# A change to a kernel

A Trainium2 kernel in raw Bass. Each change is traced through the code before it is run; then its result is given, and at the end why.

## The inputs

The reference program's inputs, by name, type and shape:

~~~text
L0_attn_a_x: float32 [8, 512, 256]
L0_attn_a_Wq: float32 [256, 256]
L0_attn_a_Wk: float32 [256, 256]
L0_attn_a_Wv: float32 [256, 256]
L0_attn_a_Wo: float32 [256, 256]
L0_attn_a_Wbeta: float32 [16, 256]
L0_attn_a_rms_weight: float32 [256]
L0_attn_b_wq: float32 [256, 256]
L0_attn_b_bq: float32 [256]
L0_attn_b_wk: float32 [256, 256]
L0_attn_b_bk: float32 [256]
L0_attn_b_wv: float32 [256, 256]
L0_attn_b_bv: float32 [256]
L0_attn_b_wo: float32 [256, 256]
L0_attn_b_bo: float32 [256]
L0_ffn_W_exp: float32 [256, 1024]
L0_ffn_b_exp: float32 [1024]
L0_ffn_up_weights: float32 [10, 512, 2, 2]
L0_ffn_up_bias: float32 [1024]
L0_ffn_down_weights: float32 [10, 512, 2, 2]
L0_ffn_W_con: float32 [1024, 256]
L0_ffn_b_con: float32 [256]
L0_ffn_down_bias: float32 [256]
L1_attn_a_log_dt: float32 [256]
L1_attn_a_log_A_real: float32 [256, 32]
L1_attn_a_A_imag: float32 [256, 32]
L1_attn_a_C_real: float32 [256, 32]
L1_attn_a_C_imag: float32 [256, 32]
L1_attn_a_W: float32 [256, 256]
L1_attn_a_b: float32 [256]
L1_attn_b_W_in: float32 [256, 1288]
L1_attn_b_conv_w: float32 [768, 4]
L1_attn_b_conv_b: float32 [768]
L1_attn_b_dt_bias: float32 [8]
L1_attn_b_A_log: float32 [8]
L1_attn_b_norm_w: float32 [512]
L1_attn_b_W_out: float32 [512, 256]
L1_ffn_weight: float32 [256, 256]
L1_ffn_gate_w: float32 [8, 256]
L1_ffn_lora_U: float32 [8, 16, 256]
L1_ffn_lora_V: float32 [8, 256, 16]
~~~

## The kernel

This version passes the check below. Parts that the changes do not touch are left out, as marked.

~~~python
from contextlib import ExitStack
import concourse.bass as bass
from concourse import mybir
ALU = mybir.AluOpType
ACT = mybir.ActivationFunctionType
F32 = mybir.dt.float32
F32R = mybir.dt.float32r
AX = mybir.AxisListType
P = 128
B, S, D = 8, 512, 256
TPB = S // P
NT = B * TPB
KD = D // P
# ... lines 14 to 16 left out
class Core:
    def __init__(self, nc, ctx):
        self.nc, self.ctx, self.sems = nc, ctx, []
# ... lines 20 to 35 left out
    def sbuf(self, name, shape, ctx=None):
        return (ctx or self.ctx).enter_context(self.nc.sbuf_tensor(name, shape, F32))
    def halves(self, name, shape, ctx=None):
        return (ctx or self.ctx).enter_context(self.nc.sbuf_tensor(name, shape, F32R))
    def psum(self, name, shape, ctx=None):
        return (ctx or self.ctx).enter_context(self.nc.psum_tensor(name, shape, F32))
    def sem(self, name, ctx=None):
        handle = self.nc.alloc_semaphore(name)
        self.sems.append(handle)
        return handle
# ... lines 46 to 54 left out
        self.core = core
# ... lines 56 to 59 left out
        core = self.core
# ... lines 61 to 63 left out
        core = self.core
# ... lines 65 to 74 left out
def row_scales(nc, core, tag, aggregated=False, load=None):
    with ExitStack() as ctx:
        scales = RowScales(core, tag, ctx)
        block = ctx.enter_context(nc.Block())
        if load is not None:
# ... lines 80 to 88 left out
class Butterfly:
# ... lines 90 to 96 left out
        self.loaded = core.sem("bf_loaded")
# ... lines 98 to 124 left out
    def run(self, nc, pool):
# ... lines 126 to 135 left out
        for n in range(2 * NSTAGE):
            up = n < NSTAGE
            rows = [self.up[:, 0, :], self.up[:, 1, :], self.up_b[:, 0, :]] if up else [
# ... lines 139 to 141 left out
            for r, row in enumerate(rows):
# ... lines 143 to 149 left out
                if n + 2 < 2 * NSTAGE and r == len(rows) - 1:
# ... lines 151 to 158 left out
def ffn_prepare(nc, core, bf, up_bias, b_con, down_bias):
    with ExitStack() as ctx:
        bias_in = core.sbuf("fp_bias_in", [P, 2, D], ctx)
        psT = [core.psum(f"fp_psT{i}", [P, 512], ctx) for i in range(2)]
        psB = core.psum("fp_psB", [P, 512], ctx)
        loaded = core.sem("fp_loaded")
# ... lines 165 to 169 left out
        NH = HID // P
# ... lines 171 to 176 left out
        def _(pe):
            for g in range(NH // 2):
                if g >= 2:
                    pe.wait_ge(ev_done, g - 1)
                for m in range(2):
                    for k in range(KD):
                        last = nc.tensor.transpose(
                            psT[g % 2][:, (m * KD + k) * P:(m * KD + k + 1) * P],
                            bf.down_t[:, k, (2 * g + m) * P:(2 * g + m + 1) * P], core.ident[:])
                last.then_inc(tr_done, 1)
            for m in range(NH):
                last = nc.tensor.matmul(psB[:, m:m + 1], bf.up_b[0:1, 0, m * P:(m + 1) * P],
# ... lines 189 to 191 left out
        def _(dve):
            for g in range(NH // 2):
                dve.wait_ge(tr_done, g + 1)
                nc.vector.tensor_copy(bf.down[:, 2 * g:2 * g + 2, :],
                                      psT[g % 2][:].rearrange("p (m d) -> p m d", m=2)).then_inc(ev_done, 1)
            dve.wait_ge(row_done, 1)
            dve.wait_ge(ub_in, 16)
            nc.vector.tensor_tensor(bf.bias_h[:], bf.bias_h[:], psB[:, 0:NH], ALU.add)
            dve.wait_ge(loaded, 32)
            nc.vector.tensor_tensor(bf.bias_y[:], bias_in[:, 0, :], bias_in[:, 1, :], ALU.add)
class FeedForward:
    NH = HID // P
    RING = 4
    TWICE = 8
    def __init__(self, nc, core, bf, tag, tile, h_lo, psT, psH, psY, back=()):
        self.nc, self.core, self.bf, self.back = nc, core, bf, back
        self.shared = len(psT) == 1
        self.psT, self.psH, self.psY = psT + psY[1:] if self.shared else psT, psH, psY
        NH = self.NH
# ... lines 211 to 214 left out
        self.x_hi = tile("x_hi", [P, KD, S], F32R)
        self.x_lo = tile("x_lo", [P, KD, S], F32R)
        self.h = tile("h", [P, self.RING, S], F32)
        self.h_hi = tile("h_hi", [P, NH, S], F32R)
        self.h_lo = nc.alloc_sbuf_tensor_at(f"{tag}_h_lo", [P, NH, S], F32R, offset=h_lo)
        sem = lambda n: core.sem(f"{tag}_{n}")
        self.xn_done, self.xb_done, self.tr_done = sem("xn_done"), sem("xb_done"), sem("tr_done")
        self.x_hi_done, self.x_lo_done = sem("x_hi_done"), sem("x_lo_done")
# ... lines 223 to 228 left out
    def tensor(self, pe, between):
        nc, psT, psH, psY, NH = self.nc, self.psT, self.psH, self.psY, self.NH
        def turn(b):
            for k in range(KD):
                if b:
                    pe.wait_ge(self.x_lo_done, KD * (b - 1) + k + 1)
                if self.shared and b >= 2 and k == 1:
                    pe.wait_ge(self.x_done, TPB * (b - 1))
                for j in range(TPB):
                    if k == 0:
                        pe.wait_ge(self.xn_done, TPB * b + j + 1)
                    last = nc.tensor.transpose(psT[k][:, j * P:(j + 1) * P], self.xn[:, j, k * P:(k + 1) * P],
                                               self.core.ident[:])
                last.then_inc(self.tr_done, 1)
        def expand(b, m):
            if NH * b + m >= 2:
                pe.wait_ge(self.h_done, NH * b + m - 1)
            cols = slice(m * P, (m + 1) * P)
            for k in range(KD):
                first, end = k == 0, k == KD - 1
                nc.tensor.matmul(psH[m % 2], self.up_hi[:, k, cols], self.x_hi[:, k, :], start=first, stop=False)
                nc.tensor.matmul(psH[m % 2], self.up_hi[:, k, cols], self.x_lo[:, k, :], start=False, stop=False)
                last = nc.tensor.matmul(psH[m % 2], self.up_lo[:, k, cols], self.x_hi[:, k, :], start=False, stop=end)
            last.then_inc(self.h_ps, 1)
        def contract(b, j):
            if TPB * b + j >= 2:
                pe.wait_ge(self.x_done, TPB * b + j - 1)
            if self.shared and j == 1 and b + 1 < B:
                pe.wait_ge(self.x_lo_done, KD * (b + 2))
            rows = slice(j * P, (j + 1) * P)
            for m in range(NH):
# ... lines 260 to 262 left out
                nc.tensor.matmul(y, self.h_hi[:, m, rows], self.down[:, m, 0, :], start=(m == 0), stop=False)
                nc.tensor.matmul(y, self.h_hi[:, m, rows], self.down[:, m, 1, :], start=False, stop=False)
                last = nc.tensor.matmul(y, self.h_lo[:, m, rows], self.down[:, m, 0, :], start=False, stop=(m == NH - 1))
# ... lines 266 to 268 left out
        for b in range(B):
            pe.wait_ge(self.x_lo_done, KD * (b + 1))
# ... lines 271 to 279 left out
    def scalar(self, act, between):
        nc, core, psT, psH, NH = self.nc, self.core, self.psT, self.psH, self.NH
        def normalize(b, j):
# ... lines 283 to 285 left out
            nc.scalar.activation(self.xn[:, j, :], core.X[:, t, :], ACT.Identity, bias=core.shift[:, t:t + 1],
                                 scale=core.rstd[:, t:t + 1]).then_inc(self.xn_done, 1)
        def take_turned(b):
            for k in range(KD):
# ... lines 290 to 292 left out
                nc.scalar.activation(self.x_hi[:, k, :], psT[k], ACT.Identity).then_inc(self.x_hi_done, 1)
# ... lines 294 to 313 left out
    def vector(self, dve, between, after_rows=lambda b, j: None):
        nc, core, bf, psT, psY, NH = self.nc, self.core, self.bf, self.psT, self.psY, self.NH
        tt = nc.vector.tensor_tensor
        def split_up(k):
            nc.vector.tensor_copy(self.up_hi[:, k, :], bf.up[:, k, :]).then_inc(self.up_hi_done, 1)
            dve.wait_ge(self.up_hi_done, k + 1)
            tt(self.up_lo[:, k, :], bf.up[:, k, :], self.up_hi[:, k, :], ALU.subtract).then_inc(self.up_done, 1)
        def split_down(n):
            half = slice(n * NH // 2, (n + 1) * NH // 2)
            nc.vector.tensor_copy(self.down[:, half, 0, :], bf.down[:, half, :]).then_inc(self.down_hi_done, 1)
            dve.wait_ge(self.down_hi_done, n + 1)
            tt(self.down[:, half, 1, :], bf.down[:, half, :], self.down[:, half, 0, :],
               ALU.subtract).then_inc(self.down_done, 1)
        def rest_of_turned(b):
            for k in range(KD):
                dve.wait_ge(self.x_hi_done, KD * b + k + 1)
                tt(self.x_lo[:, k, :], psT[k], self.x_hi[:, k, :], ALU.subtract).then_inc(self.x_lo_done, 1)
        def parts_of_hidden(b, m):
# ... lines 332 to 336 left out
            tt(self.h_lo[:, m, :], self.h[:, n % self.RING, :], self.h_hi[:, m, :],
               ALU.subtract).then_inc(self.h_lo_done, 1)
# ... lines 339 to 347 left out
        for loaded in self.back[0:1]:
# ... lines 349 to 352 left out
        for loaded in self.back[1:2]:
# ... lines 354 to 372 left out
def ffn_stage(nc, core, bf, tag, beside):
    with ExitStack() as ctx:
# ... lines 375 to 378 left out
        beside.allocate(core, ctx)
        block = ctx.enter_context(nc.Block())
        @block.sync
        def _(sp):
            beside.load(sp)
        @block.tensor
        def _(pe):
            ffn.tensor(pe, lambda b, m: beside.tensor(nc, pe, b, m))
        @block.scalar
        def _(act):
            ffn.scalar(act, lambda b: beside.scalar(nc, act, b))
            beside.move_taps(nc, act)
        @block.vector
        def _(dve):
            ffn.vector(dve, lambda b, m: beside.vector(nc, dve, b, 0) if m == FeedForward.NH else None,
                       lambda b, j: beside.vector(nc, dve, b, j + 1))
E_LORA, R_LORA = 8, 16
class MixtureWeights:
    def __init__(self, nc, core):
        ER = E_LORA * R_LORA
# ... lines 399 to 405 stand in the diff
        sp.dma_start(self.tg[:, :, ER:], gate_t.rearrange("(k p) n -> p k n", p=P)).then_inc(self.loaded, 16)
        sp.dma_start(self.base[:], weight_t.rearrange("(k p) n -> p k n", p=P)).then_inc(self.loaded, 16)
        sp.dma_start(self.v[:], v).then_inc(self.loaded, 16)
def mixture_stage(nc, core, mx, tag, beside=None, out=None):
    with ExitStack() as ctx:
        ER = E_LORA * R_LORA
# ... lines 412 to 422 stand in the diff
        sem = lambda n: core.sem(f"{tag}_{n}", ctx)
        xn_done, tr_done, xnT_done, tg_ps, b_ps, max_done, shifted, exp_done = (
            sem("xn_done"), sem("tr_done"), sem("xnT_done"), sem("tg_ps"), sem("b_ps"), sem("max_done"),
            sem("shifted"), sem("exp_done"))
# ... lines 427 to 432 stand in the diff
            @block.sync
            def _(sp):
                beside.load(sp)
        if out is not None:
            @block.sync
            def _(sp):
                to = out.rearrange("b (t p) d -> p (b t) d", p=P)
                for n in range(2 * B):
                    sp.wait_ge(x_done, n + 1)
                    sp.dma_start(to[:, 2 * n:2 * n + 2, :], core.X[:, 2 * n:2 * n + 2, :]).then_inc(stored, 16)
                sp.wait_ge(stored, 16 * 2 * B)
        @block.scalar
        def _(act):
            def normalize(b):
                if b:
                    act.wait_ge(tr_done, KD * b)
                for j in range(TPB):
                    t = TPB * b + j
                    nc.scalar.activation(xn[:, j, :], core.X[:, t, :], ACT.Identity, bias=core.shift[:, t:t + 1],
                                         scale=core.rstd[:, t:t + 1]).then_inc(xn_done, 1)
            def copy_turned(b):
                for k in range(KD):
# ... lines 455 to 462 stand in the diff
                act.wait_ge(shifted, b + 1)
                nc.scalar.activation(gate[:], gate[:], ACT.Exp).then_inc(exp_done, 1)
                if b + 1 < B:
                    copy_turned(b + 1)
                if b + 2 < B:
                    normalize(b + 2)
# ... lines 469 to 483 stand in the diff
                        last = nc.tensor.transpose(psT[k][:, j * P:(j + 1) * P],
                                                   xn[:, j, k * P:(k + 1) * P], core.ident[:])
                    last.then_inc(tr_done, 1)
            def gates(b):
                pe.wait_ge(xnT_done, KD * (b + 1))
                if b:
                    pe.wait_ge(tg_done, 2 * b)
                for j in range(TPB):
                    for k in range(KD):
                        last = nc.tensor.matmul(pair[:, j // 2, j % 2, :], xnT[:, b % 2, k, j * P:(j + 1) * P],
                                                mx.tg[:, k, :], start=(k == 0), stop=(k == KD - 1))
                last.then_inc(tg_ps, 1)
# ... lines 496 to 518 stand in the diff
            turn(0)
            for b in range(B + 1):
                if b < B:
                    gates(b)
                if b:
                    low_rank(b - 1)
                if b + 1 < B:
                    turn(b + 1)
                if b < B:
                    base(b)
                    turn_gated(b)
        @block.vector
        def _(dve):
            def add_rows(b, h):
                t = TPB * b + 2 * h
                dve.wait_ge(y_ps, 2 * b + h + 1)
                dve.wait_ge(xn_done, TPB * (b + 1))
                nc.vector.tensor_tensor(core.X[:, t:t + 2, :], psB[:, b % 2, h], core.X[:, t:t + 2, :],
                                        ALU.add).then_inc(x_done, 1)
            def statistics(b):
                if out is not None:
                    return
                for j in range(TPB):
                    dve.wait_ge(x_done, 2 * b + j // 2 + 1)
                    nc.vector.bn_stats(core.bn[:, TPB * b + j, :], core.X[:, TPB * b + j, :]).then_inc(bn_done, 1)
# ... lines 544 to 549 stand in the diff
                nc.vector.tensor_reduce(gmax[:], pair[:, :, :, ER:], AX.X, ALU.max).then_inc(max_done, 1)
                dve.wait_ge(max_done, b + 1)
                if b:
                    dve.wait_ge(tg_done, 2 * b)
                nc.vector.tensor_tensor(gate[:], pair[:, :, :, ER:], spread(gmax[:], [P, 2, 2, G], 3),
                                        ALU.subtract).then_inc(shifted, 1)
                if b:
                    add_rows(b - 1, 0)
                dve.wait_ge(exp_done, b + 1)
                nc.vector.tensor_reduce(gsum[:], gate4, AX.X, ALU.add).then_inc(sum_done, 1)
                dve.wait_ge(sum_done, b + 1)
                nc.vector.reciprocal(gsum[:], gsum[:]).then_inc(inv_done, 1)
                dve.wait_ge(inv_done, b + 1)
                nc.vector.scalar_tensor_tensor(gate4, gate4, 1.0 / R_LORA, spread(gsum[:], [P, TPB, G], 2),
                                               ALU.mult, ALU.mult).then_inc(gate_done, 1)
                dve.wait_ge(gate_done, b + 1)
                if b:
                    dve.wait_ge(tgT_ps, b)
                for h in range(2):
                    nc.vector.tensor_tensor(
# ... lines 570 to 578 stand in the diff
NMODE = 32
CPT = P // NMODE
NMT = D // CPT
NJ = 32
NI = S // NJ
NF = S // P
HB = S // 2
NFT = HB // P
ROUND = 1.5 * 2.0 ** 23
PI = 3.141592653589793
class LongConv:
    def __init__(self, nc, core, ctx, sources):
        self.sources = sources
        self.fwd = core.sbuf("lc_fwd", [P, TPB, S], ctx)
        self.fwd_in, self.loaded = core.sem("lc_fwd_in"), core.sem("lc_loaded")
# ... lines 594 to 606 left out
class ConvTaps:
# ... lines 608 to 626 left out
        self.loaded = core.sem("ck_loaded")
# ... lines 628 to 635 left out
    def tensor(self, nc, pe, b, m):
# ... lines 637 to 642 left out
        for t in range(m * per, (m + 1) * per):
            strip = slice(t % TPB * NJ, (t % TPB + 1) * NJ)
# ... lines 645 to 649 left out
    def move_taps(self, nc, act):
# ... lines 651 to 653 left out
        for q in range(TPB):
            for r in range(TPB):
                nc.scalar.activation(to[r * NJ:(r + 1) * NJ, q], taps[q * NJ:(q + 1) * NJ, r],
                                     ACT.Identity).then_inc(self.kT_done, 1)
# ... lines 658 to 663 left out
    def spread_taps(self, nc, act, q):
        f = (self.f_re, self.f_im)[q]
        to = self.fm[:, q].rearrange("p t (i c) -> p t i c", c=CPT)
        for c in range(CPT):
            nc.scalar.activation(to[:, :, :, c], f[:], ACT.Identity, scale=self.chan[:, c:c + 1]).then_inc(self.act_n, 1)
# ... lines 669 to 703 left out
    def vector(self, nc, dve, b, j):
# ... lines 705 to 712 left out
        half = lambda u: slice(u * HALF, (u + 1) * HALF)
# ... lines 714 to 719 left out
        def cmul(o_re, o_im, a_re, a_im, b_re, b_im, s0, s1):
            step(tt(s0, a_re, b_re, ALU.mult))
            step(tt(s1, a_im, b_im, ALU.mult))
            step(tt(o_re, s0, s1, ALU.subtract))
# ... lines 724 to 727 left out
        if at == (0, 3):
# ... lines 729 to 735 left out
            step(tt(FR, TURN, RN, ALU.subtract))
# ... lines 737 to 746 left out
        if at == (1, 4):
            step(tt(f[:, 0, :], f[:, 0, :], f[:, 2, :], ALU.subtract))
# ... lines 749 to 753 left out
        if b == 2 and j > 2:
            step(tt(g_im[:, half(j - 3)], g_im[:, half(j - 3)], g_re[:, half(j - 3)], ALU.subtract))
# ... lines 756 to 780 left out
        if at == (4, 2):
            step(tt(self.f_re[:], f3[0], f3[1], ALU.subtract))
# ... lines 783 to 786 left out
        if at == (5, 0):
            step(stt(self.f_im[:], f3[0], -1.0, f3[1], ALU.mult, ALU.subtract))
# ... lines 789 to 837 left out
def conv_stage(nc, core, lc, tag):
    with ExitStack() as ctx:
# ... lines 840 to 844 left out
        g = core.sbuf(f"{tag}_g", [P, 2, 2, KD, S], ctx)
# ... lines 846 to 848 left out
        sem = lambda n: core.sem(f"{tag}_{n}", ctx)
# ... lines 850 to 856 left out
        def _(act):
            def normalize(i):
                if i >= 2:
                    act.wait_ge(f_ps, 4 * (i - 1))
                for k in range(TPB):
                    for b in range(2):
                        t = (i * 2 + b) * TPB + k
                        nc.scalar.activation(xn[:, i % 2, k, b, :], core.X[:, t, :], ACT.Identity,
# ... lines 865 to 921 left out
        def _(pool):
            def add(out, a, b):
                return nc.gpsimd.tensor_tensor(out, a, b, ALU.add)
            for i in range(PAIRS):
                for s, (ft, blk) in enumerate(steps):
                    halves = lambda q: prod[:, s % 2, q].rearrange("p r c b d -> p r c (b d)")
# ... lines 928 to 930 left out
                    if blk == 0:
                        add(y[:, i % 2, 0, ft], halves(0)[:, :, 0], halves(0)[:, :, 1]).then_inc(y_done, 2)
                        add(y[:, i % 2, 1, ft], halves(1)[:, :, 0], halves(1)[:, :, 1]).then_inc(part_done, 1)
                    else:
                        add(part[:], halves(0)[:, :, 0], halves(0)[:, :, 1]).then_inc(part_done, 1)
# ... lines 936 to 979 left out
def conv_constants():
# ... lines 981 to 983 left out
    turn = np.pi * (((2 * f + 1) * l) % (2 * S)) / S
# ... lines 985 to 989 left out
NH = 16
HD = D // NH
# ... lines 992 to 1000 left out
def distance_attention_stage(nc, core, bf, tag, wq, wk, bq, bk, wv, bv, wo, bo, sel):
    with ExitStack() as ctx:
        sbf = lambda n, s: core.sbuf(f"{tag}_{n}", s, ctx)
        sb16 = lambda n, s: ctx.enter_context(nc.sbuf_tensor(f"{tag}_{n}", s, BF16))
        parts_d = nc.dram_tensor(f"{tag}_parts_dram", [B * 2 * KD * 3, P, S], BF16).ap()
        lens_d = nc.dram_tensor(f"{tag}_lens_dram", [B, 3, 2 * NH, S], BF16).ap()
# ... lines 1007 to 1013 left out
        sq = bf.up[:].rearrange("p k (a s) -> p (k a) s", s=S)
        xn = bf.up[:, 0, :].rearrange("p (j d) -> p j d", d=D)
        oT = bf.down[:].rearrange("p (g two) d -> p g (two d)", two=2)
        xnT = sbf("xnT", [P, KD, S])
        raw = sbf("raw", [P, S])
        rest = sbf("rest", [P, S])
        parts = sb16("parts", [P, 2, 3, S])
        lens = sb16("lens", [P, 3, S])
        stack = sb16("stack", [P, 2, 2, HPT, S])
        va = sbf("va", [P, 2, TPB, NH * VW + PAD - VW])
        at_dist = nc.sbuf_base
        dist = sbf("dist", [P, 2, HPT, TPB, S])
        mq = sbf("mq", [P, 2, HPT, TPB])
        at_weights = nc.sbuf_base
        pT = sbf("pT", [P, HPT, 2, 2, S])
# ... lines 1029 to 1032 left out
        psT = core.psum(f"{tag}_psT", [P, 2, 2, 512], ctx)
        psO = core.psum(f"{tag}_psO", [P, 512], ctx)
        free = dist[:, 1].rearrange("p i q s -> p (i q s)")
        sq0 = free[:, 0:2 * KD * S].rearrange("p (k s) -> p k s", s=S)
        xn0 = free[:, 2 * KD * S:2 * KD * S + TPB * D].rearrange("p (j d) -> p j d", d=D)
        word, half = 4, HPT * TPB * S * 4
        at_rows = at_dist + half + (2 * KD * S + TPB * D) * word
        places = {"up_hi": at_weights, "up_lo": at_weights + KD * HID * word, "down": at_weights + 2 * KD * HID * word,
                  "h_hi": at_dist, "h_lo": at_dist + half // 2, "xn": at_rows, "x_hi": at_rows + TPB * D * word,
                  "x_lo": at_rows + (TPB * D + KD * S) * word, "h": at_rows + (TPB * D + 2 * KD * S) * word}
        tile = lambda n, shape, dtype: nc.alloc_sbuf_tensor_at(f"f1_{n}", shape, dtype, offset=places[n])
        ffn = FeedForward(nc, core, bf, "f1", tile, places["h_lo"], [psO[:]], [psT[:, 0, n, :] for n in range(2)],
                          [psT[:, 1, n, :] for n in range(2)])
        sem = lambda n: core.sem(f"{tag}_{n}", ctx)
        loaded, va_set, nbq_done = sem("loaded"), sem("va_set"), sem("nbq_done")
# ... lines 1048 to 1085 left out
        end_banks = ring + [psT[:, n // 2, n % 2, :] for n in range(4)]
        def at(b, per, c):
            r, k = b
            return k * per + c if r is None else r * (2 * per) + (k * per + c)
        def reach(eng, semaphore, value):
            if type(value) is not int or value > 0:
# ... lines 1092 to 1096 left out
        def past(b):
            return None if b[0] is None and b[1] == 0 else ago(b, 1)
        def nth(b, use):
            if b is None:
# ... lines 1101 to 1103 left out
            if b[0] is None and b[1] == 0:
                return len(PRO) + FIRST[use]
            if b[0] is None and b[1] == B - 1:
                return (B - 1) * LOOP + TO_FULL + LAST[use]
            return at(b, LOOP, TO_FULL + FULL[use])
        def bank(b, use):
            if b == "end":
                return end_banks[END[use] % 7]
            if b is None or b[0] is None:
# ... lines 1113 to 1121 left out
        def _(sp):
# ... lines 1123 to 1145 left out
            def load(b, g):
                u, half = g % 2, slice(g % 2 * P // 2, (g % 2 + 1) * P // 2)
# ... lines 1148 to 1193 left out
        def _(pe):
# ... lines 1195 to 1205 left out
            def turn_block(b, g, u):
# ... lines 1207 to 1210 left out
                for kb in range(2):
                    for q in range(TPB):
                        k = 2 * f + kb
                        last = turn(psT[:, u % 2, kb, q * P:(q + 1) * P],
# ... lines 1215 to 1228 left out
            def turn_rows(b, own, k):
# ... lines 1230 to 1232 left out
                for j in range(TPB):
                    rows = (xn0 if b is None else xn)[:, j, k * P:(k + 1) * P]
                    last = turn(to[:, j * P:(j + 1) * P], rows, core.ident[:])
                last.then_inc(ring_in, 1)
            def project(b, p):
                to = fill(b, ("pj", p))
                pe.wait_ge(ring_out, nth(b, ("trx", KD - 1)) + 1)
                for k in range(KD):
                    last = mm(to[:], wqk[:, p // KD, k, (p % KD) * P:(p % KD + 1) * P], xnT[:, k, :],
                              start=(k == 0), stop=(k == KD - 1))
                last.then_inc(ring_in, 1)
            def lengths(b, own):
                to = fill(b, ("len",))
                pe.wait_ge(sq_done, at(own, NPR, NPR))
                for p in range(NPR):
                    squares = (sq0 if b is None else sq)[:, p, :]
                    last = mm(to[p * PAD:(p + 1) * PAD, :], sel_sb[:, p, :], squares, start=True, stop=True)
                last.then_inc(ring_in, 1)
            def project_v(b, j):
                to = fill(b, ("v", j))
                for k in range(KD):
                    last = mm(to[:, 0:D], xnT[:, k, j * P:(j + 1) * P], wv_sb[:, k, :],
# ... lines 1255 to 1405 left out
        def _(act):
            a = nc.scalar.activation
            def normalise(b):
                core.apart(act)
                for j in range(TPB):
                    t = at(b, TPB, j)
                    a((xn0 if b[0] is None and b[1] == 0 else xn)[:, j, :], core.X[:, t, :], ACT.Identity, bias=core.shift[:, bass.ds(t, 1)],
# ... lines 1413 to 1419 left out
            def weights(b, g, u):
# ... lines 1421 to 1423 left out
                a(pT[:, u // 2, u % 2], psT[:, u % 2], ACT.Exp).then_inc(exp_done, 1)
# ... lines 1425 to 1453 left out
        def _(pool):
# ... lines 1455 to 1464 left out
            def finish_split(b, own, p):
                pool.wait_ge(ring_out, nth(b, ("pj", p)) + 1)
                core.behind(pool)
                nc.gpsimd.tensor_tensor((sq0 if b is None else sq)[:, p, :], raw[:], raw[:],
# ... lines 1469 to 1474 left out
                nc.gpsimd.tensor_tensor(parts[:, p % 2, 2, :], rest[:], parts[:, p % 2, 1, :],
                                        ALU.subtract).then_inc(split_done, 1)
# ... lines 1477 to 1506 left out
        def _(dve):
# ... lines 1508 to 1525 left out
            def take_rows(b, k):
                ps = drain(b, ("trx", k))
                copy(xnT[:, k, :], ps[:]).then_inc(ring_out, 1)
            def take_projection(b, own, p):
# ... lines 1530 to 1540 left out
                tt(rest[:], raw[:], parts[:, p % 2, 0, :], ALU.subtract).then_inc(rest_done, 1)
            def first_length(b, own):
# ... lines 1543 to 1547 left out
                tt(r, ps, lens[:, 0, :], ALU.subtract).then_inc(ring_out, 1)
            def other_lengths(b, own):
# ... lines 1550 to 1553 left out
                tt(lens[:, 2, :], r, lens[:, 1, :], ALU.subtract).then_inc(len_done, 1)
# ... lines 1555 to 1696 left out
        self.loaded = core.sem("sw_loaded")
# ... lines 1698 to 1706 left out
def state_space_stage(nc, core, tag, sw):
    with ExitStack() as ctx:
# ... lines 1709 to 1712 left out
        xnT = sbf("xnT", [P, KD, S])
        padded = sbf("padded", [P, NCT, TAPS - 1 + S])
        xbc2 = sbf("xbc", [P, 2, NCT, S])
# ... lines 1716 to 1736 left out
        sem = lambda n: core.sem(f"{tag}_{n}", ctx)
        loaded, cleared, scaled = sw.loaded, sem("cleared"), sem("scaled")
        a_exp = sem("a_exp")
        xn_done, tr_done, xnT_done = sem("xn_done"), sem("tr_done"), sem("xnT_done")
# ... lines 1741 to 1758 left out
        def _(pe):
# ... lines 1760 to 1768 left out
            def project(b, v, p):
                if p < 2:
                    pe.wait_ge(xnT_done, b * KD + KD)
                else:
                    pe.wait_ge(p_done, b * NP_ + (p - 1))
                for k in range(KD):
                    if p < NCT:
                        lhsT, rhs = win[:, k, DI + p * P:DI + (p + 1) * P], xnT[:, k, :]
                        out = psP[:, p % 2, :]
                    else:
                        j = p - NCT
                        lhsT, rhs = xnT[:, k, j * P:(j + 1) * P], win[:, k, 0:DI]
# ... lines 1781 to 1783 left out
            def project_dt(b):
                for j in range(TPB):
                    for k in range(KD):
                        last = nc.tensor.matmul(psO[:, j * HM:(j + 1) * HM], xnT[:, k, j * P:(j + 1) * P],
# ... lines 1788 to 1795 left out
            def front():
# ... lines 1797 to 1799 left out
                pe.wait_ge(xnT_done, KD)
# ... lines 1801 to 1806 left out
            def back(b, u, more):
# ... lines 1808 to 1811 left out
                def chunk_inputs(c):
                    q = slice(c * P, (c + 1) * P)
# ... lines 1814 to 1839 left out
                for c in range(TPB):
                    q = slice(c * P, (c + 1) * P)
# ... lines 1842 to 1897 left out
        def _(act):
            a = nc.scalar.activation
            def normalise(b):
                if b:
                    act.wait_ge(tr_done, b * KD)
                for j in range(TPB):
                    t = b * TPB + j
                    a(xn[:, j, :], core.X[:, t, :], ACT.Identity, bias=core.shift[:, t:t + 1],
                      scale=core.rstd[:, t:t + 1]).then_inc(xn_done, 1)
            def take_rows(b):
                for k in range(KD):
                    act.wait_ge(tr_done, b * KD + (k + 1))
                    a(xnT[:, k, :], psP[:, k, :], ACT.Identity).then_inc(xnT_done, 1)
            def take_projection(b, v, p):
                act.wait_ge(p_ps, b * NP_ + (p + 1))
                if p < NCT:
                    if b:
                        act.wait_ge(conv_done, b * NCT)
                    a(padded[:, p, TAPS - 1:], psP[:, p % 2, :], ACT.Identity)
                    a(xbc2[:, v, p, :], psP[:, p % 2, :], ACT.Identity, scale=cw[:, p, TAPS - 1:TAPS]).then_inc(p_done, 1)
# ... lines 1918 to 1945 left out
            def back(b, u, more):
# ... lines 1947 to 1977 left out
                def take_gated(j):
# ... lines 1979 to 1981 left out
                    a(yT[:, j % 2], psX[:].rearrange("p (k q) -> p k q", k=KI), ACT.Identity).then_inc(yT_done, 1)
# ... lines 1983 to 2026 left out
        def _(dve):
# ... lines 2028 to 2033 left out
            def convolve(b, v, c):
                dve.wait_ge(p_done, b * NP_ + (c + 1))
                src, o = padded[:, c], xbc2[:, v, c, :]
                for j in range(TAPS - 1):
                    if j:
                        dve.wait_ge(tap, b * (NCT * (TAPS - 2)) + (c * (TAPS - 2) + j))
                    last = stt(o, src[:, j:j + S], cw[:, c, j:j + 1], o, ALU.mult, ALU.add)
# ... lines 2041 to 2056 left out
            def dt_sums(b, v):
# ... lines 2058 to 2064 left out
                tt(dv[:, DIF], dv[:, TOT], dv[:, CS], ALU.subtract).then_inc(dt_step, 1)
# ... lines 2066 to 2073 left out
            def back(b, u, more):
# ... lines 2075 to 2102 left out
                def output(c):
# ... lines 2104 to 2116 left out
                    stt(y[:, c, :], y[:, c, :], ymv[:, c, 0:1], z2[:, u, c, :], ALU.subtract, ALU.mult).then_inc(yz_done, 1)
# ... lines 2118 to 2147 left out
CT = 16
# ... lines 2149 to 2151 left out
def delta_inputs(nc, core, tag, x, ident, w_qk, w_vb, feat, tok_nbk, beside, cleared):
    with ExitStack() as ctx:
# ... lines 2154 to 2158 left out
        xnT = sbf("xnT", [P, 2, KD, S])
# ... lines 2160 to 2165 left out
        psT = core.psum(f"{tag}_psT", [P, 2, 512], ctx)
        psA = core.psum(f"{tag}_psA", [P, 3, 512], ctx)
        psN = core.psum(f"{tag}_psN", [P, 2, 512], ctx)
        psB = core.psum(f"{tag}_psB", [P, 512], ctx)
        sem = lambda n: core.sem(f"{tag}_{n}", ctx)
        qk_in, vb_in = sem("qk_in"), sem("vb_in")
        xn_done, tr_done, xnT_done = sem("xn_done"), sem("tr_done"), sem("xnT_done")
# ... lines 2173 to 2196 left out
        def _(sp):
# ... lines 2198 to 2206 left out
            rows = tok_nbk.rearrange("(j p) g i f -> j p i g f", p=P)
# ... lines 2208 to 2213 left out
            for n in range(NB + 1):
                o = n - 1
                if n:
                    sp.wait_ge(nbk_done, o + 1)
                    for i in range(2):
                        sp.dma_start(rows[o // 2][:, 2 * (o % 2) + i],
# ... lines 2220 to 2235 left out
        def _(pe):
            def turn_rows(n, k):
                pe.wait_ge(xn_done, 4 * n + 4)
                if n:
                    pe.wait_ge(xnT_done, KD * (n - 1) + k + 1)
                for q in range(4):
                    last = nc.tensor.transpose(psT[:, k, q * P:(q + 1) * P], xn[:, q, k * P:(k + 1) * P], core.ident[:])
                last.then_inc(tr_done, 1)
            def queries_keys(n, q):
                if q == 0:
                    pe.wait_ge(xnT_done, KD * (n + 1))
                if n or q == 3:
                    pe.wait_ge(*((silu_done, 4 * n), (v_done, 2 * n - 1), (v_done, 2 * n), (silu_done, 4 * n + 1))[q])
                for k in range(KD):
                    last = nc.tensor.matmul(psA[:, q % 3, :], xnT[:, n % 2, k, q * P:(q + 1) * P], wqk[:, k, :],
                                            start=(k == 0), stop=(k == KD - 1))
                last.then_inc(a_ps, 1)
            def values(n, m):
                pe.wait_ge(silu_done, 4 * n + 2 + m)
                for k in range(KD):
                    last = nc.tensor.matmul(psA[:, 1 + m, :], wvb[:, k, m * P:(m + 1) * P], xnT[:, n % 2, k, :],
                                            start=(k == 0), stop=(k == KD - 1))
                last.then_inc(v_ps, 1)
            def rates(n):
                if n:
                    pe.wait_ge(beta_done, n)
                for q in range(4):
                    for k in range(KD):
                        last = nc.tensor.matmul(psB[:, q * NH:(q + 1) * NH], xnT[:, n % 2, k, q * P:(q + 1) * P],
# ... lines 2265 to 2307 left out
        def _(act):
            a = nc.scalar.activation
            def take_rows(n, k):
# ... lines 2311 to 2313 left out
                a(xnT[:, n % 2, k, :], psT[:, k, :], ACT.Identity).then_inc(xnT_done, 1)
            def put(o, which):
                act.wait_ge(n_ps, 6 * o + 2 * which + 1)
                for i in range(2):
                    last = a(place(o, which, 0)[:, i], columns(psN[:, 0, :])[:, i], ACT.Identity)
# ... lines 2319 to 2328 left out
            for n in range(NB + 1):
# ... lines 2330 to 2341 left out
                if n < NB:
# ... lines 2343 to 2354 left out
                    a(beta[:, n % 2], psB[:, 0:4 * NH].rearrange("p (j h) -> p j h", h=NH),
# ... lines 2356 to 2361 left out
        def _(pool):
# ... lines 2363 to 2378 left out
            beside.load_sources(nc, pool)
# ... lines 2380 to 2488 left out
def delta_scan(nc, core, tag, kx, feat, tok_nbk, wo, rms_w, masks, beside):
    with ExitStack() as ctx:
        sbf = lambda n, s: core.sbuf(f"{tag}_{n}", s, ctx)
        G, Q, H = 4, 32, 2
        CHUNKS = S // CT
# ... lines 2494 to 2526 left out
        psB = ps("psB", [P, CT, Q])
# ... lines 2528 to 2533 left out
        sem = lambda n: core.sem(f"{tag}_{n}", ctx)
        masks_in, loaded, wo_done, eps_set, cleared, zeroed = (
            sem("masks_in"), sem("loaded"), sem("wo_done"), sem("eps_set"), sem("cleared"), sem("zeroed"))
# ... lines 2537 to 2548 left out
        beside.allocate(core, ctx)
        block = ctx.enter_context(nc.Block())
        k_d, q_d, n_d, v_d = feat
        strip = lambda n: slice(n * Q, (n + 1) * Q)
# ... lines 2553 to 2558 left out
        def _(sp):
            flat = lambda rows: rows.rearrange("p j c g t -> p (j c g t)")
# ... lines 2561 to 2567 left out
            def load_kx(c):
                for h in range(2 * G):
                    rows = slice(h * HD, (h + 1) * HD)
                    sp.dma_start(flat(kx[rows, h]), k_d[c][rows].rearrange("p j n -> p (j n)")).then_inc(kx_in, 16)
# ... lines 2572 to 2611 left out
        def _(pool):
# ... lines 2613 to 2622 left out
            beside.run(nc, pool)
        @block.tensor
        def _(pe):
            mm = nc.tensor.matmul
            pe.wait_ge(mt_done, 1)
            for h in range(H):
                for j in range(G):
                    mm(psM[h][strip(j)].rearrange("p g i t -> p (g i t)"), mT[:, 0, 0, 0, :],
                       mT[:, h].rearrange("p g i t -> p (g i t)"), start=True, stop=True, skip_group_check=True)
            def products(ch):
# ... lines 2633 to 2635 left out
                for j in range(G):
                    for g in range(G):
                        last = mm(psQ[strip(g), j], nbm[:, G * j + g].rearrange("p e t -> p (e t)"),
                                  qx[:, :, j, ch.u, g, :], start=True, stop=True, skip_group_check=True)
                last.then_inc(q_ps, 1)
            def within(ch):
                ch.wait(pe, qkx_in, 64, 64)
                for j in range(G):
                    for i in range(G):
                        last = mm(psO[strip(i), j], dm[:, i // 2, j, i % 2, :], qkx[:, :, j, i, :], start=False,
                                  stop=True, skip_group_check=True)
# ... lines 2647 to 2673 left out
            def turn(ch, more):
# ... lines 2675 to 2680 left out
                for g in range(G):
                    for j in range(G):
                        last = mm(psB[strip(j), :, 8 * g:8 * g + 8].rearrange("p t h -> p h t"),
                                  wg[:, G * j + g].rearrange("p x t -> p (x t)"), kx[:, :, j, ch.u, g, :], start=True, stop=True,
                                  skip_group_check=True)
# ... lines 2686 to 2695 left out
                for h in range(H):
                    for j in range(G):
                        for g in range(G):
                            last = mm(psD[h][strip(g), j].rearrange("p i t -> p (i t)"),
                                      wtm[:, G * j + g].rearrange("p e t -> p (e t)"),
                                      core.ident[:, h * 64:(h + 1) * 64], start=(j == 0), stop=False,
                                      skip_group_check=True)
# ... lines 2703 to 2742 left out
        def _(act):
# ... lines 2744 to 2754 left out
            def keys(ch):
# ... lines 2756 to 2758 left out
                a(split(wg[:, :, 1, :]), ng[ch.n // 2 % 2][:, :, ch.u], ACT.Identity).then_inc(wn_done, 1)
                ch.wait(act, q_ps, 1, 0)
                for e in range(2):
                    a(split(nbm[:, :, e, :]), ng[ch.n // 2 % 2][:, :, ch.u], ACT.Identity, scale=par[:, e:e + 1]).then_inc(nbm_done, 1)
            def take_out(ch):
                pos = ch.cc * CT
                ch.wait(act, o_ps, 1, 1)
                a(oTb[:, ch.j % 2, :, pos:pos + CT], psO.rearrange("p j g t -> p (j g) t"),
                  ACT.Identity).then_inc(oe_done, 1)
            def tile_ready(y, u, back):
# ... lines 2769 to 2771 left out
                a(oT[:, u], src, ACT.Identity).then_inc(oT_done, 1)
# ... lines 2773 to 2776 left out
            def turn(ch, more):
                ch.wait(act, wt_done, 1, 1)
                ch.wait(act, w_ps, 1, 0)
                for e in range(2):
                    a(wtm[:, :, e, :], wg[:, :, 0, :], ACT.Identity, scale=par[:, e:e + 1]).then_inc(wtm_done, 1)
# ... lines 2782 to 2784 left out
                a(window(pb, 7, [[8, 6], [48, 13]]), window(bg, 3 * Q + 2, [[1, 6], [Q, 13]]),
                  ACT.Identity).then_inc(pb_done, 1)
                a(window(pb, 14 * 48 + 15, [[16, 8], [128, 7]]), window(bg, 9 * Q + 8, [[1, 8], [Q, 7]]),
                  ACT.Identity).then_inc(pb_done, 1)
# ... lines 2789 to 2821 left out
        def _(dve):
# ... lines 2823 to 2883 left out
            def turn(ch, more):
# ... lines 2885 to 2891 left out
                if ch.n:
                    ch.wait(dve, x_ps, 1, 1)
                    tt(residual, vT[:, :, ch.u], psX, ALU.subtract).then_inc(wt_done, 1)
# ... lines 2895 to 2904 left out
                nc.vector.transpose(bg[:, 0:CT, :].rearrange("p t x -> p (t x)"),
                                    psB[:].rearrange("p t x -> p (t x)")).then_inc(bl_done, 1)
# ... lines 2907 to 2940 left out
def hybrid_layers_program(nc, x, ident, w_qk, w_vb, d_wo, rms_w, par, before, own,
# ... lines 2942 to 2946 left out
    with ExitStack() as ctx:
        core = Core(nc, ctx)
        tok_nbk = nc.dram_tensor("tok_nbk", [S, 4, 4, P], F32).ap()
# ... lines 2950 to 2973 left out
        mx = MixtureWeights(nc, core)
# ... lines 2975 to 2991 left out
    par, before, own = delta_constants()
# ... lines 2993 to 3023 left out
~~~

## The check

Each version is built for the chip and then run in the instruction-level simulator with its race detector on. The run must end, and the outputs must be finite and agree with the reference within bounds. A version can fail by a data race, a semaphore race, a deadlock, NaN or inf, wrong values, a read of memory that it has not written, or a refusal by the build. The simulator fills memory that was never written with NaN and refuses most reads of bytes that still belong to an earlier tile. The race detector takes semaphore waits and drains, with what follows from them, as order. Queue order serves between TensorE's matmuls and transposes, except in the row-tile case below; on another engine it does not order a compute instruction's write after an earlier compute instruction's read, whatever the distance. It also counts as data races, when nothing orders them, two engines on one PSUM bank and 32-partition quadrant, reads included; two matmuls from different row tiles of one tiling mode into one bank and quadrant; and two Pool instructions in which different Q7 cores both read or both write the same 16 partitions, the cores being counted from each operand's start partition. A wait on an engine's compute instruction covers its earlier compute instructions. Most reads of SBUF or PSUM bytes last written under another tensor's name are refused, padding included.

## Change 1, to the kernel above

~~~diff
--- before.py
+++ after.py
@@ -399,7 +399,19 @@
         self.tg = core.sbuf("mx_tg", [P, KD, ER + E_LORA])
         self.base = core.sbuf("mx_base", [P, KD, D])
         self.v = core.sbuf("mx_v", [P, D])
+        self.base_hi, self.base_lo = core.halves("mx_base_hi", [P, KD, D]), core.halves("mx_base_lo", [P, KD, D])
+        self.v_hi, self.v_lo = core.halves("mx_v_hi", [P, D]), core.halves("mx_v_lo", [P, D])
         self.loaded = core.sem("mx_loaded")
+        self.hi_done, self.lo_done = core.sem("mx_hi_done"), core.sem("mx_lo_done")
+    def high_parts(self, nc, act):
+        act.wait_ge(self.loaded, 64)
+        nc.scalar.activation(self.base_hi[:], self.base[:], ACT.Identity).then_inc(self.hi_done, 1)
+        nc.scalar.activation(self.v_hi[:], self.v[:], ACT.Identity).then_inc(self.hi_done, 1)
+    def low_parts(self, nc, dve):
+        dve.wait_ge(self.hi_done, 1)
+        nc.vector.tensor_tensor(self.base_lo[:], self.base[:], self.base_hi[:], ALU.subtract).then_inc(self.lo_done, 1)
+        dve.wait_ge(self.hi_done, 2)
+        nc.vector.tensor_tensor(self.v_lo[:], self.v[:], self.v_hi[:], ALU.subtract).then_inc(self.lo_done, 1)
     def load(self, sp, weight_t, gate_t, u_t, v):
         ER = E_LORA * R_LORA
         sp.dma_start(self.tg[:, :, 0:ER], u_t.rearrange("(k p) n -> p k n", p=P)).then_inc(self.loaded, 16)
@@ -412,11 +424,14 @@
         G = E_LORA
         xn = core.sbuf(f"{tag}_xn", [P, TPB, D], ctx)
         xnT = core.sbuf(f"{tag}_xnT", [P, 2, KD, S], ctx)
+        x_hi = core.halves(f"{tag}_x_hi", [P, 2, KD, S], ctx)
+        x_lo = core.halves(f"{tag}_x_lo", [P, 2, KD, S], ctx)
         gate = core.sbuf(f"{tag}_gate", [P, 2, 2, G], ctx)
         gmax = core.sbuf(f"{tag}_gmax", [P, 2, 2], ctx)
         gsum = core.sbuf(f"{tag}_gsum", [P, TPB], ctx)
         tg = core.sbuf(f"{tag}_tg", [P, TPB, ER], ctx)
-        tgT = core.sbuf(f"{tag}_tgT", [P, TPB * P], ctx)
+        tgT_hi = core.halves(f"{tag}_tgT_hi", [P, TPB * P], ctx)
+        tgT_lo = core.halves(f"{tag}_tgT_lo", [P, TPB * P], ctx)
         psT = [core.psum(f"{tag}_psT{i}", [P, 512], ctx) for i in range(2)]
         psG = core.psum(f"{tag}_psG", [P, 2, 512], ctx)
         psB = core.psum(f"{tag}_psB", [P, 2, 2, 2, D], ctx)
@@ -427,6 +442,7 @@
         sum_done, inv_done, gate_done, tg_done, tgT_ps, tgT_done, y_ps, x_done, bn_done, stored = (
             sem("sum_done"), sem("inv_done"), sem("gate_done"), sem("tg_done"), sem("tgT_ps"), sem("tgT_done"),
             sem("y_ps"), sem("x_done"), sem("bn_done"), sem("stored"))
+        x_hi_done, x_lo_done, tgT_lo_done = sem("x_hi_done"), sem("x_lo_done"), sem("tgT_lo_done")
         pair = psG[:, :, 0:2 * (ER + G)].rearrange("p g (t n) -> p g t n", t=2)
         block = ctx.enter_context(nc.Block())
         if beside is not None:
@@ -455,8 +471,11 @@
                     act.wait_ge(tr_done, KD * b + k + 1)
                     if b >= 2:
                         act.wait_ge(b_ps, b - 1)
+                    nc.scalar.activation(x_hi[:, b % 2, k, :], psT[k][:], ACT.Identity).then_inc(x_hi_done, 1)
                     nc.scalar.activation(xnT[:, b % 2, k, :], psT[k][:], ACT.Identity).then_inc(xnT_done, 1)
             normalize(0)
+            if beside is not None:
+                mx.high_parts(nc, act)
             copy_turned(0)
             normalize(1)
             for b in range(B):
@@ -469,15 +488,16 @@
                 act.wait_ge(tgT_ps, b + 1)
                 if b:
                     act.wait_ge(y_ps, 2 * b)
-                nc.scalar.activation(tgT[:], psT[0][:], ACT.Identity).then_inc(tgT_done, 1)
+                nc.scalar.activation(tgT_hi[:], psT[0][:], ACT.Identity).then_inc(tgT_done, 1)
         @block.tensor
         def _(pe):
             def turn(b):
                 for k in range(KD):
                     if b:
                         pe.wait_ge(xnT_done, KD * (b - 1) + k + 1)
+                        pe.wait_ge(x_lo_done, KD * (b - 1) + k + 1)
                     if b >= 2 and k == 0:
-                        pe.wait_ge(tgT_done, b - 1)
+                        pe.wait_ge(tgT_lo_done, b - 1)
                     for j in range(TPB):
                         if k == 0:
                             pe.wait_ge(xn_done, TPB * b + j + 1)
@@ -496,23 +516,34 @@
             def base(b):
                 if b >= 2:
                     pe.wait_ge(x_done, 2 * (b - 1))
+                pe.wait_ge(x_lo_done, KD * (b + 1))
+                if b == 0:
+                    pe.wait_ge(mx.lo_done, 2)
                 for j in range(TPB):
+                    out, rows = psB[:, b % 2, j // 2, j % 2, :], slice(j * P, (j + 1) * P)
                     for k in range(KD):
-                        last = nc.tensor.matmul(psB[:, b % 2, j // 2, j % 2, :], xnT[:, b % 2, k, j * P:(j + 1) * P],
-                                                mx.base[:, k, :], start=(k == 0 and j % 2 == 0), stop=False,
-                                                skip_group_check=True)
+                        nc.tensor.matmul(out, x_hi[:, b % 2, k, rows], mx.base_hi[:, k, :],
+                                         start=(k == 0 and j % 2 == 0), stop=False, skip_group_check=True)
+                        nc.tensor.matmul(out, x_hi[:, b % 2, k, rows], mx.base_lo[:, k, :],
+                                         start=False, stop=False, skip_group_check=True)
+                        last = nc.tensor.matmul(out, x_lo[:, b % 2, k, rows], mx.base_hi[:, k, :],
+                                                start=False, stop=False, skip_group_check=True)
                 last.then_inc(b_ps, 1)
             def turn_gated(b):
                 pe.wait_ge(xnT_done, KD * min(b + 1, B - 1) + 1)
+                pe.wait_ge(x_lo_done, KD * min(b + 1, B - 1) + 1)
                 for j in range(TPB):
                     pe.wait_ge(tg_done, 2 * b + j // 2 + 1)
                     last = nc.tensor.transpose(psT[0][:, j * P:(j + 1) * P], tg[:, j, :], core.ident[:])
                 last.then_inc(tgT_ps, 1)
             def low_rank(b):
-                pe.wait_ge(tgT_done, b + 1)
+                pe.wait_ge(tgT_lo_done, b + 1)
                 for j in range(TPB):
-                    last = nc.tensor.matmul(psB[:, b % 2, j // 2, j % 2, :], tgT[:, j * P:(j + 1) * P], mx.v[:],
-                                            start=False, stop=True, skip_group_check=True)
+                    out, rows = psB[:, b % 2, j // 2, j % 2, :], slice(j * P, (j + 1) * P)
+                    nc.tensor.matmul(out, tgT_hi[:, rows], mx.v_hi[:], start=False, stop=False, skip_group_check=True)
+                    nc.tensor.matmul(out, tgT_hi[:, rows], mx.v_lo[:], start=False, stop=False, skip_group_check=True)
+                    last = nc.tensor.matmul(out, tgT_lo[:, rows], mx.v_hi[:], start=False, stop=True,
+                                            skip_group_check=True)
                     if j % 2:
                         last.then_inc(y_ps, 1)
             pe.wait_ge(mx.loaded, 64)
@@ -544,6 +575,17 @@
                 for t in range(TPB * b, TPB * (b + 1)):
                     dve.wait_ge(bn_done, t + 1)
                     nc.vector.bn_aggr(core.mv[:, t, :], core.bn[:, t, :])
+            def rest_of_rows(b):
+                for k in range(KD):
+                    dve.wait_ge(x_hi_done, KD * b + k + 1)
+                    nc.vector.tensor_tensor(x_lo[:, b % 2, k, :], psT[k][:], x_hi[:, b % 2, k, :],
+                                            ALU.subtract).then_inc(x_lo_done, 1)
+            def rest_of_gated(b):
+                dve.wait_ge(tgT_done, b + 1)
+                nc.vector.tensor_tensor(tgT_lo[:], psT[0][:], tgT_hi[:], ALU.subtract).then_inc(tgT_lo_done, 1)
+            rest_of_rows(0)
+            if beside is not None:
+                mx.low_parts(nc, dve)
             gate4 = gate[:].rearrange("p g t e -> p (g t) e")
             for b in range(B):
                 dve.wait_ge(tg_ps, b + 1)
@@ -570,9 +612,12 @@
                         tg[:, 2 * h:2 * h + 2, :].rearrange("p t (e r) -> p t e r", e=G),
                         pair[:, h, :, 0:ER].rearrange("p t (e r) -> p t e r", e=G),
                         spread(gate[:, h], [P, 2, G, R_LORA], 3), ALU.mult).then_inc(tg_done, 1)
+                if b + 1 < B:
+                    rest_of_rows(b + 1)
                 if b:
                     add_rows(b - 1, 1)
                     statistics(b - 1)
+                rest_of_gated(b)
             for h in range(2):
                 add_rows(B - 1, h)
             statistics(B - 1)
~~~

### Trace

1. The hunks in order.
- `MixtureWeights.__init__`: float32r tiles `base_hi/lo`, `v_hi/lo`; semaphores `hi_done`, `lo_done`; `high_parts` on ScalarE, `low_parts` on VectorE.
- `mixture_stage` tiles: `x_hi`, `x_lo` [P, 2, KD, S]; `tgT` becomes `tgT_hi`, `tgT_lo`.
- Semaphores `x_hi_done`, `x_lo_done`, `tgT_lo_done`.
- `copy_turned`: a new activation `x_hi <- psT[k]` before the `xnT` one; `high_parts` called after `normalize(0)`.
- ScalarE loop: writes `tgT_hi` from `psT[0]`.
- `turn`: waits on `x_lo_done`, and on `tgT_lo_done` in place of `tgT_done`.
- `base`, `turn_gated`, `low_rank`: three matmuls for one, new waits; banks of `psB`, `psT[0]`.
- VectorE: `rest_of_rows` reads `psT[k]`, `rest_of_gated` reads `psT[0]`; `low_parts`; the calls inside the loop.

2. Space and operands. B = 8, KD = 2, TPB = 4, S = 512, D = 256. Per partition: `base_hi/lo` 2 × 2048, `v_hi/lo` 2 × 1024, `x_hi/lo` 2 × 8192, one more `tgT` 2048: 24576 bytes. The tiles live beside them are in lines left out, so the total cannot be formed. Each new VectorE subtraction has at most one PSUM input, `psT[k]` or `psT[0]`, and an SBUF output. Each new matmul pairs float32r with float32r, both starting at partition 0, and writes D = 256 fp32 columns, half a bank. The Trainium skill does not say what a compute engine may write as float32r; no fault is drawn from that.

3. Who reads `psT[k]` now? ScalarE, in `copy_turned(b)`, for each k:
- `act.wait_ge(tr_done, KD * b + k + 1)`
- `activation(x_hi[:, b % 2, k, :], psT[k][:], ...).then_inc(x_hi_done, 1)`
- `activation(xnT[:, b % 2, k, :], psT[k][:], ...).then_inc(xnT_done, 1)`

VectorE, in `rest_of_rows(b)`:
- `dve.wait_ge(x_hi_done, KD * b + k + 1)`
- `tensor_tensor(x_lo[...], psT[k][:], x_hi[...], ALU.subtract)`

`psT[k]` is [P, 512] fp32, 2048 bytes a partition: one whole bank, all four quadrants, for all three reads.

4. Is the VectorE read ordered against the second ScalarE read? Trip b = 0, k = 0. ScalarE passes `tr_done >= 1`, reads `psT[0]` into `x_hi`, raises `x_hi_done` to 1. Its next instruction reads `psT[0]` again into `xnT`, with no wait between. `rest_of_rows(0)` is the first printed VectorE work of the block; its only wait is `x_hi_done >= 1`. That wait covers the `x_hi` activation and earlier ScalarE instructions, and the `xnT` activation comes later. VectorE does not wait on `xnT_done` there. In the other direction, in `copy_turned` ScalarE waits on nothing from VectorE before the `xnT` activation: its waits there are `tr_done` and, for b >= 2, `b_ps`, both placed before the `x_hi` activation. The VectorE read is released by the end of the `x_hi` activation; the ScalarE read only follows that activation in program order, with no wait between.

5. The other trips. b = 0, k = 1: `x_hi_done >= 2` covers the k = 0 `xnT` read but not the k = 1 one on `psT[1]`. Middle trip, `rest_of_rows(4)` in VectorE trip 3: earlier waits are `tg_ps >= 4` (behind `xnT_done >= 8`, batch 3) and `exp_done >= 4`, whose Exp stands before `copy_turned(4)`. Waits 9 and 10 on `x_hi_done` leave `xnT_done` 9 and 10 uncovered at the matching read. Last, `rest_of_rows(7)`: values 15 and 16, the same gap. The Trainium skill, "PSUM — Partial Sum Buffer", states that two different engines on one bank and quadrant collide, a ScalarE read with a VectorE read included, and the check counts such a pair as a data race. Finding: an unordered ScalarE read and VectorE read of `psT[0]` at b = 0, k = 0.

6. Does anything block before that point? ScalarE: `normalize(0)`, then `high_parts` waits `loaded >= 64`, the value TensorE already waits for with `pe.wait_ge(mx.loaded, 64)`; four DMAs × 16 = 64. `turn(0)` needs `xn_done` 1..4 only. The pair of step 4 is reached.

7. `rest_of_gated(b)`. It waits `tgT_done >= b + 1`, raised by the ScalarE read of `psT[0]` into `tgT_hi`; so that pair is ordered. While b + 2 < B, the next ScalarE read of `psT[0]` is `copy_turned(b + 2)` behind `tr_done`, and `turn(b + 2)` waits `tgT_lo_done >= b + 1` at k = 0. Overwrite of `tgT_lo` at b = 1: `low_rank(0)` read it; ScalarE waited `y_ps >= 2` before raising `tgT_done` to 2, which carries the order. Closed by `act.wait_ge(y_ps, 2 * b)`.

8. TensorE writes into `psT`. `turn(1)` k = 0 waits `xnT_done >= 1` and `x_lo_done >= 1`: both readers of batch 0. `turn_gated(0)` waits both at 3, batch 1's k = 0 readers. `turn_gated(7)` waits both at 15, reached by batch 7, k = 0. Each writer stands behind both readers.

9. Slots of `x_hi`, `x_lo`. Slot 0 is rewritten at b = 2. `act.wait_ge(b_ps, 1)` follows `base(0)`, the TensorE reader. VectorE's read of `x_hi` slot 0 raised `x_lo_done` to 2, which `base(0)` waited for, so `b_ps` covers it. The `x_lo` rewrite follows `x_hi_done >= 5`, behind the same `b_ps`. `base(b)` reads after `x_lo_done >= 2(b + 1)`, which implies `x_hi` complete.

10. A cycle? `turn_gated(0)` needs `x_lo_done >= 3` from `rest_of_rows(1)`, which needs `copy_turned(1)`, which needs `turn(1)`, issued before `base(0)`. `rest_of_gated(0)` needs `tgT_done >= 1` from `turn_gated(0)`; the VectorE work it depends on stands earlier. Trip 1: `add_rows(0, 0)` needs `y_ps >= 1` from `low_rank(0)`, which needs `tgT_lo_done >= 1` from trip 0. `turn(2)` needs the same value. Last trip: `low_rank(7)` needs `tgT_lo_done >= 8`, given before the final `add_rows`. Every wait is met by earlier work.

11. Weight halves. `low_parts` waits `hi_done` 1 and 2 before each read; `base(0)` waits `lo_done >= 2`, which also covers `v_hi`, `v_lo`. The split runs only where `beside is not None`; the calls of `mixture_stage` are left out, so their order is not traced.

12. Accumulation. `start` stays on the first matmul with k = 0 and j even, one for each bank `psB[:, b % 2, j // 2]`; the odd j finds clear bits and overwrites, later matmuls add. Only the lo × lo term is dropped.

13. Weighing. Steps 7 to 12 close or rest on unseen lines. The build comes first, but no printed line shows a refusal, and the 24 KiB of growth cannot be set against a total. The pair of step 4 lacks any order on every schedule and arises at the first turned block of the mixture stage. Forecast: a data race, the ScalarE `xnT` activation and the VectorE `x_lo` subtraction both reading bank `psT[0]`.

Verdict before the run: it fails with a data race (chance of passing: 5 in 100).

### Result

The version failed with a data race.

~~~text
PsumBankConflict: PSUM bank conflict (core 0): DVE READ(m1_psT0) and the earlier Activation READ(m1_psT0) both use PSUM bank 0, partitions 0-31, and nothing orders them: the earlier instruction is Activation instruction #1466 and engine DVE is only synchronized with Activation instructions through #1465.
Prior Instruction I-24868 : ACT Activation out=[dt.float32@m1_xnT_set:[[2048, 128], [1, 512]]] in=[dt.float32@m1_psT0_set:[[512, 128], [1, 512]], 0, 1, 0] func=ActivationFunctionType.Identity  update:S[m1_xnT_done]++1
Current Instruction I-25606 : DVE TensorTensor wait:S[m1_x_hi_done]>=1 out=[dt.float32r@m1_x_lo_set:[[2048, 128], [1, 512]]] in=[dt.float32@m1_psT0_set:[[512, 128], [1, 512]], dt.float32r@m1_x_hi_set:[[2048, 128], [1, 512]]] op=AluOpType.subtract  update:S[m1_x_lo_done]++1
~~~

## Trying a fix

Steps 3 to 5 found this fault. The earlier Activation, #1466, is the `m1_xnT` read of `m1_psT0`; the DVE subtraction's `m1_x_hi_done` >= 1 reaches only #1465. A repair must put both ScalarE reads behind that wait; exchanging the activations does so for every batch and k.

~~~diff
--- before.py
+++ after.py
@@ -472,6 +472,6 @@
                     if b >= 2:
                         act.wait_ge(b_ps, b - 1)
+                    nc.scalar.activation(xnT[:, b % 2, k, :], psT[k][:], ACT.Identity).then_inc(xnT_done, 1)
                     nc.scalar.activation(x_hi[:, b % 2, k, :], psT[k][:], ACT.Identity).then_inc(x_hi_done, 1)
-                    nc.scalar.activation(xnT[:, b % 2, k, :], psT[k][:], ACT.Identity).then_inc(xnT_done, 1)
             normalize(0)
             if beside is not None:
~~~

`x_hi_done` now follows both reads of `psT[k]`, so VectorE's existing wait covers them. `xnT_done` alone no longer covers the `x_hi` read, but `turn` and `turn_gated` also wait on `x_lo_done`, which follows it. Counts and space stay unchanged, and no wait is added, so no new cycle arises. The remaining risk is a fault hidden behind this one, such as the order of the mixture stages or the accuracy of the split, which rests on left-out lines. Chance of passing: 82 in 100.

The patched version passed the check.

The run confirms that the exchange is enough in the simulator: the patched version passes, though it was not run on a chip. The patch cures the fault, since `x_hi_done` now follows both ScalarE reads of `psT[k]`. It keeps the whole change and gives up only the overlap of the `xnT` read with the subtraction, which the bank rule forbids. The try's "must" is too strict: with the activations left in the failing order, a VectorE wait for `xnT_done` >= `KD * b + k + 1` before each subtraction would order the pair too. That variant was not run.

## Why change 1 failed

The deciding rule is that two engines may not use one PSUM bank and quadrant unordered, reads included; the check counts it, and the Trainium skill, "PSUM — Partial Sum Buffer", states it. Before the change VectorE did not read `psT` in `mixture_stage`, so ScalarE's copies met no second reader.

On a chip, by that page, overlapping reads raise `PSUM_COLLISION`, status 1004, and mostly return wrong data.

The trace in hindsight. Step 4 decided it, and its reading holds. Step 2 left the space total and the float32r outputs open; the failing version was already built and run up to the conflict, so the build accepts both, and the 24576 bytes recount correctly.

Step 11 rested on the left-out calls of `mixture_stage`; the patched version leaves the weight split unchanged and passes, which settles that doubt for the simulator. The first run stopped at the first pair, so it did not test the later trips of step 5; the patched version ran through them without a conflict. No second fault showed.

To carry over. When a change adds an access to a PSUM bank on another engine, list every access of the other engines to the same quadrants of that bank, reads included. Check that each is ordered before or after the new one by waits and what follows from them, or let the new reader take an SBUF copy behind a wait on that copy.
